# A change to a kernel

A Trainium2 kernel in raw Bass. Each change is traced through the code before it is run; then its result is given, and at the end why.

## The inputs

From the reference program:

~~~python
kernel_name = 'mk_prb_d1_jaxref_r4_e87aea'
_drawn_inputs = setup_inputs
def setup_inputs(seed: int=0):
    np.random.seed(seed)
    _w = jnp.asarray
    def _L0_attn_setup():
        import jax, jax.numpy as jnp
        import numpy as np
        B, S, D = (2, 512, 256)
        H = 16
        DK = 256
        DV = 256
        EPS = 1e-05
        key = jax.random.key(seed)
        k1, k2, k3, k4 = jax.random.split(key, 4)
        x = jax.random.normal(k1, (B, S, D), dtype=jnp.float32)
        Wq = jax.random.normal(k2, (DK, D), dtype=jnp.float32) * 0.02
        Wk = jax.random.normal(k3, (DK, D), dtype=jnp.float32) * 0.02
        Wv = jax.random.normal(k4, (DV, D), dtype=jnp.float32) * 0.02
        return {'x': x, 'Wq': Wq, 'Wk': Wk, 'Wv': Wv}
    _L0_attn_in = _L0_attn_setup()
    def _L0_ffn_setup():
        import jax, jax.numpy as jnp
        import numpy as np
        D_MODEL = 256
        HIDDEN = 1024
        NUM_EXPERTS = 8
        TOP_K = 2
        key = jax.random.key(seed)
        k_x, k_g, k_in, k_out = jax.random.split(key, 4)
        bound_in = 1.0 / HIDDEN
        bound_out = 1.0 / D_MODEL
        x = jax.random.normal(k_x, (2, 512, D_MODEL), dtype=jnp.float32)
        w_gate = jax.random.uniform(k_g, (NUM_EXPERTS, D_MODEL), dtype=jnp.float32, minval=-D_MODEL ** (-0.5), maxval=D_MODEL ** (-0.5))
        w_in = jax.random.uniform(k_in, (NUM_EXPERTS, HIDDEN, D_MODEL), dtype=jnp.float32, minval=-bound_in, maxval=bound_in)
        w_out = jax.random.uniform(k_out, (NUM_EXPERTS, D_MODEL, HIDDEN), dtype=jnp.float32, minval=-bound_out, maxval=bound_out)
        return {'x': x, 'w_gate': w_gate, 'w_in': w_in, 'w_out': w_out}
    _L0_ffn_in = _L0_ffn_setup()
    _d = {'L0_attn_x': _L0_attn_in['x'], 'L0_attn_Wq': _L0_attn_in['Wq'], 'L0_attn_Wk': _L0_attn_in['Wk'], 'L0_attn_Wv': _L0_attn_in['Wv'], 'L0_ffn_w_gate': _L0_ffn_in['w_gate'], 'L0_ffn_w_in': _L0_ffn_in['w_in'], 'L0_ffn_w_out': _L0_ffn_in['w_out']}
    _x0 = _d['L0_attn_x']
    _d['L0_attn_x'] = jax.random.normal(jax.random.fold_in(jax.random.key(seed), 1), (4, 1024, 256), dtype=_x0.dtype)
    del _x0
    return _d
def setup_inputs(seed=0):
    import zlib
    import numpy as np
    out = dict(_drawn_inputs(seed))
    spreads = {}
    factors = {'L0_attn_Wq': 8.0,
     'L0_attn_Wk': 8.0,
     'L0_attn_Wv': 8.0,
     'L0_ffn_w_gate': 22.411,
     'L0_ffn_w_in': 8.0,
     'L0_ffn_w_out': 8.0}
    for name, (base, spread) in spreads.items():
        noise = np.random.default_rng([zlib.crc32(name.encode()), seed]).standard_normal(out[name].shape)
        drawn = base * np.exp(spread * noise) if base else spread * noise
        out[name] = jnp.asarray(drawn.astype(out[name].dtype))
    for name, factor in factors.items():
        out[name] = (out[name] * factor).astype(out[name].dtype)
    return out
~~~

## The kernel

This version passes the check below. Parts that the changes do not touch are left out, as marked.

~~~python
import concourse.bass as bass
from concourse import mybir
from contextlib import ExitStack
FP32 = mybir.dt.float32
FP32R = mybir.dt.float32r
BF16 = mybir.dt.bfloat16
ALU = mybir.AluOpType
ACT = mybir.ActivationFunctionType
AX = mybir.AxisListType
P = 128
EPS = 1e-5
BIG = 3e38
def attention_and_experts(nc, x, wq_t, wk_t, wv_t, wg_t, w_in, w_out_t, out):
    BATCH, S, D = x.shape
    T = BATCH * S
    NT = T // P
    KT = D // P
    HEADS = 16
    DH = D // HEADS
    NB = HEADS * BATCH
    TB = T // NB
    G = D // DH
    POS = TB * G
    NKT = POS // P
    HALF = POS // 2
    TC = 4
    CH = TC * P
    NC = T // CH
    BC = CH // TB
    E, HID, _ = w_in.shape
    HU = HID // 2 // P
    VW = DH + 1
    TERMS_Q = (0, 1, 2, 0, 1, 0)
    TERMS_K = (0, 0, 0, 1, 1, 2)
    FR = DH * len(TERMS_Q)
    SR = FR + 3
    SLOTS = 4
    TPB = NT // BATCH
    x_v = x.rearrange("a (t p) d -> p (a t) d", p=P)
    out_v = out.rearrange("a (t p) d -> p (a t) d", p=P)
    qk_d = nc.dram_tensor("qk_d", [2, KT * P, T], FP32, kind="Internal").ap()
# ... lines 42 to 48 stand in the diff
        def sb(name, shape, dt=FP32):
            return ctx.enter_context(nc.sbuf_tensor(name, shape, dt))
        def sem(name, n=None):
            if n is None:
                return ctx.enter_context(nc.semaphore(name))
            return [ctx.enter_context(nc.semaphore(f"{name}{i}")) for i in range(n)]
        acc = sb("acc", [P, NT, D])
# ... lines 56 to 74 stand in the diff
        var = sb("var", [P, TC])
        veps = sb("veps", [P, TC])
        rstd = sb("rstd", [P, TC])
# ... lines 78 to 83 stand in the diff
        oh1 = sb("oh1", [P, NT, E])
        oh2 = sb("oh2", [P, NT, E])
        lm = sb("lm", [P, NT, E])
        gates = sb("gates", [P, NT, E])
        top1 = sb("top1", [P, NT])
        top2 = sb("top2", [P, NT])
        first = sb("first", [P, NT])
# ... lines 91 to 96 left out
        xttl = sb("xttl", [P, 2, KT, P], FP32R)
        wp = sb("wp", [P, 4, POS])
        win = [wp[:, 2 * s, :].rearrange("p (h d) -> p h d", h=HU) for s in range(2)]
# ... lines 100 to 106 stand in the diff
        kf = sb("kf", [SR, SLOTS, POS], BF16)
        vb = sb("vb", [P, 2, NKT, VW])
        negm = sb("negm", [P, 2, NKT])
        mrest = sb("mrest", [P, 2, NKT])
        mpart = sb("mpart", [P, 2, 32], BF16)
        mt32 = sb("mt32", [P, 2, 32], BF16)
        ot = sb("ot", [P, 4, 2, TB])
        rden = sb("rden", [P, 4, 4])
        att = sb("att", [P, D])
# ... lines 116 to 120 left out
        brstd = sb("brstd", [P, BATCH])
        bshift = sb("bshift", [P, BATCH])
        ps = ctx.enter_context(nc.psum_tensor("ps", [P, 8, 512], FP32))
# ... lines 124 to 130 stand in the diff
        PV_BANK = 6
        TR_BANK = 7
        w_small = sem("w_small")
# ... lines 134 to 137 left out
        mv_done = sem("mv_done")
        veps_done = sem("veps_done")
        rstd_done = sem("rstd_done")
# ... lines 141 to 160 stand in the diff
        gates_done = sem("gates_done")
        dq_in = sem("dq_in", 4)
        hi_done = sem("hi_done", 2)
# ... lines 164 to 167 left out
        w_in_s = sem("w_in_s", 2)
        first_half = sem("first_half")
        m_ready = sem("m_ready")
        mh_done = sem("mh_done")
        ml_done = sem("ml_done")
# ... lines 173 to 177 left out
        vb_in = sem("vb_in", 2)
# ... lines 179 to 198 left out
        o_out = sem("o_out", 2)
        def feature_loads(n):
            block_rows = bass.ds(n * DH, DH)
            for first_row, terms in ((0, 3), (3, 2), (5, 1)):
                rows = slice(first_row * DH, (first_row + terms) * DH)
# ... lines 204 to 209 stand in the diff
            def load_x(c, k, p):
                sp.wait_ge(x_in[p], 16 * k)
                sp.dma_start(acc[:, bass.ds(TC * c, TC), :], x_v[:, bass.ds(TC * c, TC), :]).then_inc(x_in[p], 16)
            def load_weights(e):
                for s in range(2):
                    if s == 0:
                        sp.wait_ge(first_half, e)
                    else:
                        sp.wait_ge(ml_done, KT * e)
                    rows = bass.ds(e * HID + s * HU * P, HU * P)
                    sp.dma_start(win[s], w_in.rearrange("e h d -> (e h) d")[rows, :]
                                 .rearrange("(p h) d -> p h d", h=HU)).then_inc(w_in_s[s], 16)
                    sp.dma_start(wout[s], w_out_t.rearrange("e h d -> (e h) d")[rows, :]
                                 .rearrange("(p h) d -> p h d", h=HU)).then_inc(w_in_s[s], 16)
            load_x(0, 0, 0)
# ... lines 225 to 234 stand in the diff
            with sp.Fori(0, NT // 2) as k:
                for p in range(2):
                    sp.wait_ge(y_ready[p], 4 * k)
                    for half, src in ((xtth, xth_d), (xttl, xtl_d)):
                        sp.dma_start(half[:, p].bitcast(FP32), src[:, :, bass.ds((2 * k + p) * P, P)]
                                     .rearrange("k p t -> p k t")).then_inc(xtt_in[p], 16)
            def features(n, slot):
# ... lines 242 to 249 stand in the diff
                sp.dma_start(max_d[par], mt32[:, par]).then_inc(mrow_out[par], 16)
                sp.wait_ge(mrow_out[par], 16 * (gen_slot + 1))
                for c in range(3):
                    sp.dma_start(qf[FR + c:FR + c + 1, slot, :].rearrange("o (t q r) -> o t q r", q=4, r=32),
                                 max_d[par].rearrange("(q c t) r -> c t q r", q=4, c=4)[c:c + 1]
                                 ).then_inc(mrow_in[slot], 16)
            max_rows(0, 0, 0, 0, 0)
            def step(i, u):
                n = SLOTS * i + u
                sp.wait_ge(pv_done[3], 2 * n)
# ... lines 260 to 263 left out
            def step_features(i, u):
                for h in range(2):
                    sp.wait_ge(st_ready[h], NKT * (SLOTS * i + u + 1))
                features(SLOTS * i + u + SLOTS, u)
            with sp.Fori(0, NB // SLOTS - 1) as i:
# ... lines 269 to 271 left out
            for u in range(SLOTS - 1):
                step(NB // SLOTS - 1, u)
            with sp.Fori(0, NC // 2) as k:
# ... lines 275 to 281 stand in the diff
        def _(pool):
            nc.gpsimd.memset(ident[:], 0.0).then_inc(const_step, 1)
            nc.gpsimd.memset(onesm[:], 1.0 / P).then_inc(const_step, 1)
            for value, tile in ((-0.5, mhalf), (EPS, epst), (0.0, zero)):
                nc.gpsimd.memset(tile[:], value).then_inc(const_step, 1)
            for e in range(E):
                nc.gpsimd.memset(rank[:, e:e + 1], float(E - e)).then_inc(const_step, 1)
            pool.wait_ge(const_step, 5 + E)
            nc.gpsimd.affine_select(out=ident[:], in_=ident[:], compare_op=ALU.not_equal, fill=1.0,
                                    base=0, pattern=[[-1, P]], channel_multiplier=1).then_inc(const_step, 1)
            with pool.Fori(0, NC // 2) as k:
                for p in range(2):
                    c = 2 * k + p
                    pool.wait_ge(mv_done, 2 * (c + 1))
                    nc.gpsimd.tensor_tensor(veps[:], var[:], epst[:, 0:TC], ALU.add).then_inc(veps_done, 1)
# ... lines 297 to 303 stand in the diff
                        pool.wait_ge(hi_done[f], 2 * k + p + 1)
                        nc.gpsimd.tensor_tensor(dq[p][f], dq[p][f], third[p][f][0], ALU.subtract).then_inc(r1_done[f], 1)
                    for f in range(2):
                        pool.wait_ge(mid_done[f], 2 * k + p + 1)
                        nc.gpsimd.tensor_tensor(third[p][f][2], dq[p][f], third[p][f][1],
                                                ALU.subtract).then_inc(lo_done[f], 1)
            def max_thirds(nth, par, gen):
# ... lines 311 to 313 left out
                c0, c1, c2 = (mpart[:, par, 8 * c:8 * c + 8] for c in range(3))
                nc.gpsimd.tensor_tensor(c0, negm[:, par], zero[:], ALU.add).then_inc(msplit, 1)
                pool.wait_ge(msplit, 4 * nth + 1)
                nc.gpsimd.tensor_tensor(mrest[:, par], negm[:, par], c0, ALU.subtract).then_inc(msplit, 1)
                pool.wait_ge(msplit, 4 * nth + 2)
                nc.gpsimd.tensor_tensor(c1, mrest[:, par], zero[:], ALU.add).then_inc(msplit, 1)
                pool.wait_ge(msplit, 4 * nth + 3)
                nc.gpsimd.tensor_tensor(c2, mrest[:, par], c1, ALU.subtract).then_inc(msplit, 1)
            def residual(pair):
                pool.wait_ge(norm_done, pair + 1)
                nc.gpsimd.tensor_tensor(xn[:, bass.ds(pair, 1), :].rearrange("p o d -> p (o d)"),
# ... lines 325 to 331 stand in the diff
                if residuals:
                    residual(j - 1)
                if maxima:
# ... lines 335 to 337 left out
            with pool.Fori(1, NB // 2 - 1) as j:
                pair_of_steps(j)
            pair_of_steps(NB // 2 - 1, maxima=False)
            residual(NB // 2 - 1)
            pool.wait_ge(fin_d, 6)
            nc.gpsimd.tensor_tensor(brstd[:], bvar[:], mhalf[:, 0:BATCH], ALU.pow).then_inc(fin_pool, 1)
        @block.scalar
# ... lines 345 to 372 stand in the diff
                    act.wait_ge(qk_ready, 4 * c + o + 1)
                    nc.scalar.copy(stage[:, o, :], ps[:, QK_BANK[o], :]).then_inc(qk_evac, 1)
# ... lines 375 to 398 stand in the diff
                    for b in range(BC):
                        act.dma_start(dq[p][f][b * DH:(b + 1) * DH].rearrange("d (g t) -> d g t", t=TB),
                                      qk_d[f].rearrange("(g d) t -> d g t", d=DH)
                                      [:, :, bass.ds(c * CH + b * TB, TB)]).then_inc(dq_in[2 * p + f], 16)
            def split_qk(c, p, gen):
                for f in range(2):
                    act.wait_ge(dq_in[2 * p + f], 16 * BC * (gen + 1))
                    nc.scalar.copy(third[p][f][0], dq[p][f]).then_inc(hi_done[f], 1)
                for f in range(2):
                    act.wait_ge(r1_done[f], c + 1)
                    nc.scalar.copy(third[p][f][1], dq[p][f]).then_inc(mid_done[f], 1)
                for f in range(2):
                    act.wait_ge(mid_done[f], c + 1)
                    act.wait_ge(lo_done[f], c + 1)
                    for r in range(3):
                        act.dma_start(third_d[f, r, bass.ds(c * P, P), :], third[p][f][r]
# ... lines 415 to 421 stand in the diff
            nc.scalar.activation(ex[:], gap[:], ACT.Exp).then_inc(gexp_done, 1)
            with act.Fori(0, NC // 2 - 1) as k:
                load_qk(2 * k + 1, 1, k)
# ... lines 425 to 427 left out
            load_qk(NC - 1, 1, NC // 2 - 1)
            split_qk(NC - 2, 0, NC // 2 - 1)
            split_qk(NC - 1, 1, NC // 2 - 1)
# ... lines 431 to 437 stand in the diff
            def exps(n, kt):
                for h in range(2):
                    act.wait_ge(pv_done[kt % 4], 2 * n + kt // 4)
                    act.wait_ge(st_ready[h], NKT * n + kt + 1)
                    nc.scalar.activation(wp[:, kt % 4, h * HALF:(h + 1) * HALF], ps[:, ST_BANK[h], :],
                                         ACT.Exp).then_inc(exp_done[h], 1)
            def pv_out_at(i, u):
# ... lines 445 to 447 left out
                nc.scalar.copy(ot[:, :, u % 2, :], ps[:, PV_BANK, 0:4 * TB].rearrange("p (g t) -> p g t", t=TB)
                               ).then_inc(pv_evac, 1)
            def step(i, u, before=True):
                for kt in range(NKT):
# ... lines 452 to 456 left out
            with act.Fori(1, NB // SLOTS) as i:
                for u in range(SLOTS):
                    step(i, u)
            pv_out_at(NB // SLOTS - 1, SLOTS - 1)
            act.wait_ge(fin_d, 7)
            with act.Fori(0, BATCH) as b:
                for p in range(2):
                    g = 2 * b + p
                    act.wait_ge(o_done, 2 * b)
                    nc.scalar.activation(xnc[:, p], xn[:, bass.ds(TC * g, TC), :], ACT.Identity,
                                         bias=bshift[:, bass.ds(b, 1)], scale=brstd[:, bass.ds(b, 1)]
# ... lines 468 to 474 stand in the diff
                    nc.vector.bn_stats(st[:, t, :], acc[:, bass.ds(TC * c + t, 1), :].rearrange("p o d -> p (o d)")
                                       ).then_inc(stats_done, 1)
                dve.wait_ge(stats_done, TC * (c + 1))
                nc.vector.tensor_tensor(part[:, 0], st[:, :, 1], st[:, :, 4], ALU.add).then_inc(part_done, 1)
                nc.vector.tensor_tensor(part[:, 1], st[:, :, 1], st[:, :, 4], ALU.subtract).then_inc(part_done, 1)
                nc.vector.tensor_tensor(part[:, 2], st[:, :, 2], st[:, :, 5], ALU.add).then_inc(part_done, 1)
                dve.wait_ge(part_done, 4 * c + 3)
                nc.vector.tensor_scalar(mean[:], part[:, 0], 0.5, None, ALU.mult).then_inc(mv_done, 1)
                nc.vector.scalar_tensor_tensor(out=part[:, 3], in0=part[:, 1], scalar=0.25, in1=part[:, 1],
                                               op0=ALU.mult, op1=ALU.mult).then_inc(part_done, 1)
                dve.wait_ge(part_done, 4 * c + 4)
                nc.vector.scalar_tensor_tensor(out=var[:], in0=part[:, 2], scalar=1.0 / D, in1=part[:, 3],
# ... lines 487 to 543 stand in the diff
                steps[0] += 1
# ... lines 545 to 551 stand in the diff
                g(nc.vector.tensor_tensor(eq[:], logits[:], wide(top), ALU.is_equal))
                g(nc.vector.tensor_tensor(eq[:], eq[:], rank[:].unsqueeze(1).to_broadcast([P, NT, E]), ALU.mult))
                g(nc.vector.reduce_max(first[:], eq[:], AX.X))
                g(nc.vector.tensor_tensor(onehot[:], eq[:], wide(first), ALU.is_equal))
            pick(lg, top1, oh1)
            g(nc.vector.scalar_tensor_tensor(out=lm[:], in0=oh1[:], scalar=-BIG, in1=lg[:], op0=ALU.mult, op1=ALU.add))
            pick(lm, top2, oh2)
            nc.vector.tensor_tensor(gap[:], top2[:], top1[:], ALU.subtract).then_inc(gap_done, 1)
            dve.wait_ge(gexp_done, 1)
            g(nc.vector.tensor_scalar(gs[:], ex[:], 1.0, None, ALU.add))
# ... lines 562 to 565 left out
            nc.vector.tensor_tensor(gates[:], lm[:], eq[:], ALU.add).then_inc(gates_done, 1)
            dve.wait_ge(gates_done, 1)
            with dve.Fori(0, NT // 2) as k:
                for p in range(2):
                    tile = acc[:, bass.ds(2 * k + p, 1), :].rearrange("p o d -> p (o d)")
                    for e in range(E):
                        if e % 2 == 0:
                            dve.wait_ge(y_ready[p], 4 * k + e // 2 + 1)
                        dve.wait_ge(ff_step[p], E * k + e)
                        nc.vector.scalar_tensor_tensor(
                            out=tile, in0=ps[:, 4 * p + e // 2, (e % 2) * D:(e % 2 + 1) * D],
                            scalar=gates[:, bass.ds(2 * k + p, 1), e:e + 1].rearrange("p o e -> p (o e)"),
                            in1=tile, op0=ALU.mult, op1=ALU.add).then_inc(ff_step[p], 1)
            dve.wait_ge(ff_step[1], E * NT // 2)
            nc.vector.memset(ps[:, PV_BANK, :], 0.0).then_inc(att_const, 1)
# ... lines 581 to 587 left out
            def max_transpose(nth, par, gen):
                dve.wait_ge(msplit, 4 * (nth + 1))
                dve.wait_ge(mrow_out[par], 16 * gen)
                nc.vector.transpose(mt32[:, par], mpart[:, par]).then_inc(mt_done, 1)
            o = ps[:, TR_BANK, :].rearrange("p (g c v) -> p g c v", g=4, c=4)
            def denominators(pair):
                dve.wait_ge(tr_done, pair + 1)
                nc.vector.reciprocal(rden[:], o[:, :, :, DH]).then_inc(rden_done, 1)
# ... lines 596 to 601 left out
            def statistics(pair):
                dve.wait_ge(y_done, pair + 1)
                nc.vector.bn_stats(ystat[:, bass.ds(pair, 1), :].rearrange("p o s -> p (o s)"),
                                   xn[:, bass.ds(pair, 1), :].rearrange("p o d -> p (o d)")).then_inc(ystat_done, 1)
# ... lines 606 to 629 left out
            last = NB // SLOTS - 1
            for u in range(SLOTS):
                step(last, u, pair=2 * last + u // 2 - 1, has_max=u < 2, has_rows=u < 3)
            denominators(NB // 2 - 1)
            normalise(NB // 2 - 1)
            statistics(NB // 2 - 1)
# ... lines 636 to 640 left out
            nc.vector.tensor_copy(bmean[:], ps[:, 0, 0:2 * BATCH].rearrange("p (b s) -> p b s", s=2)).then_inc(fin_d, 1)
            dve.wait_ge(fin_d, 2)
            nc.vector.tensor_tensor(dev2[:], bmv[:, :, 0], bmean[:, :, 0], ALU.subtract).then_inc(fin_d, 1)
# ... lines 644 to 646 left out
            nc.vector.tensor_tensor(bvar[:], bmean[:, :, 1], ps[:, 1, 0:BATCH], ALU.add).then_inc(fin_d, 1)
            dve.wait_ge(fin_d, 5)
            nc.vector.tensor_scalar(bvar[:], bvar[:], EPS, None, ALU.add).then_inc(fin_d, 1)
            dve.wait_ge(fin_pool, 1)
            nc.vector.scalar_tensor_tensor(out=bshift[:], in0=bmean[:, :, 0], scalar=-1.0, in1=brstd[:],
                                           op0=ALU.mult, op1=ALU.mult).then_inc(fin_d, 1)
            with dve.Fori(0, NC // 2) as k:
# ... lines 654 to 660 stand in the diff
            def transposes(c, k, p):
                pe.wait_ge(xn_done, TC * (c + 1))
                pe.wait_ge(xtl_done, KT * c)
                for kt in range(KT):
                    for t in range(TC):
                        last = nc.tensor.transpose(ps[:, XT_BANK[kt], t * P:(t + 1) * P],
                                                   xnc[:, p, t, kt * P:(kt + 1) * P], ident[:])
                    last.then_inc(xt_psum[p], 1)
            def project_qk(c, p):
                pe.wait_ge(xtl_done, KT * (c + 1))
                for o in range(4):
                    pe.wait_ge(qk_evac, 4 * c + o - 1 if o > 1 else 4 * c)
                    products = [(w, v, kt) for w, v in ((wqkh, xth), (wqkh, xtl), (wqkl, xth)) for kt in range(KT)]
                    for i, (w, v, kt) in enumerate(products):
# ... lines 675 to 741 stand in the diff
                    pe.wait_ge(ff_step[p], E * k)
                    for j in range(E // 2):
                        products = [(v, m, kt) for kt in range(KT) for v, m in ((xtth, mth), (xtth, mtl), (xttl, mth))]
                        for i, (v, m, kt) in enumerate(products):
                            last = nc.tensor.matmul(ps[:, 4 * p + j, :], v[:, p, kt, :],
                                                    m[:, kt, 2 * j:2 * j + 2, :].rearrange("p e d -> p (e d)"),
                                                    start=i == 0, stop=i == len(products) - 1)
                        last.then_inc(y_ready[p], 1)
            def max_scores(i, u, n, qt):
# ... lines 751 to 753 left out
                for h in range(2):
                    last = nc.tensor.matmul(ps[:, MAX_BANK[qt % 2] + h, :], qf[0:FR, u, qt * P:(qt + 1) * P],
                                            kf[0:FR, u, h * HALF:(h + 1) * HALF], start=True, stop=True)
                last.then_inc(max_ready[qt % 2], 1)
            def scores(i, u, n, kt):
                if kt == 0:
                    pe.wait_ge(mrow_in[u], 48 * (i + 1))
                for h in range(2):
                    pe.wait_ge(exp_done[h], NKT * n + kt)
                    nc.tensor.matmul(ps[:, ST_BANK[h], :], kf[0:SR, u, kt * P:(kt + 1) * P],
                                     qf[0:SR, u, h * HALF:(h + 1) * HALF], start=True, stop=True
# ... lines 765 to 771 stand in the diff
                for j in range(4):
                    last = nc.tensor.matmul(ps[32 * j:32 * j + VW, PV_BANK, 0:POS // 4], vb[:, par, kt, :],
                                            wp[:, kt % 4, j * (POS // 4):(j + 1) * (POS // 4)],
                                            start=kt == 0, stop=kt == NKT - 1, tile_position=(0, 32 * j))
                last.then_inc(pv_done[kt % 4], 1)
            def to_token_rows(pair):
                pe.wait_ge(pv_evac, 2 * pair + 2)
                pe.wait_ge(norm_done, pair)
                for g in range(4):
                    last = nc.tensor.transpose(ps[:, TR_BANK, g * P:(g + 1) * P],
                                               ot[:, g].rearrange("p b t -> p (b t)"), ident[:])
                last.then_inc(tr_done, 1)
            def step(i, u, pair=None, before=True, has_max=True):
                n = SLOTS * i + u
                for kt in range(0, NKT, 2):
# ... lines 787 to 791 left out
                    for t in (kt - 2, kt - 1):
                        if kt:
                            sum_values(n, u % 2, 2 * i + u // 2, t)
                        elif before:
                            sum_values(n - 1, (u - 1) % 2, 2 * i + (u - 1) // 2, NKT + t)
                    if kt == 2 and pair is not None:
                        to_token_rows(pair)
            for p in range(2):
                pe.wait_ge(ff_step[p], E * NT // 2)
# ... lines 801 to 820 left out
            nc.tensor.matmul(ps[:, 1, 0:BATCH], onesm[:], dev2[:], start=True, stop=True).then_inc(fin_pe, 1)
# ... lines 822 to 846 left out
~~~

## The check

Each version is built for the chip and then run in the instruction-level simulator with its race detector on. The run must end, and the outputs must be finite and agree with the reference within bounds. A version can fail by a data race, a semaphore race, a deadlock, NaN or inf, wrong values, a read of memory that it has not written, or a refusal by the build. The simulator fills memory that was never written with NaN and refuses most reads of bytes that still belong to an earlier tile.

## Change 1, to the kernel above

~~~diff
--- before.py
+++ after.py
@@ -42,7 +42,7 @@
     third_d = nc.dram_tensor("third_d", [2, 3, NB * DH, POS], BF16, kind="Internal").ap()
     xth_d = nc.dram_tensor("xth_d", [KT, P, T], FP32, kind="Internal").ap()
     xtl_d = nc.dram_tensor("xtl_d", [KT, P, T], FP32, kind="Internal").ap()
-    v_d = nc.dram_tensor("v_d", [P, NB, NKT, VW], FP32, kind="Internal").ap()
+    v_d = nc.dram_tensor("v_d", [T, 2, NKT * VW], FP32, kind="Internal").ap()
     max_d = nc.dram_tensor("max_d", [2, P, 32], BF16, kind="Internal").ap()
     ctx = ExitStack()
     with ctx:
@@ -56,19 +56,17 @@
         xn = sb("xn", [P, NT, D])
         mth = sb("mth", [P, KT, E, D], FP32R)
         mtl = sb("mtl", [P, KT, E, D], FP32R)
-        wqk = sb("wqk", [P, 2, KT, D])
         wqkh = sb("wqkh", [P, 2, KT, D], FP32R)
         wqkl = sb("wqkl", [P, 2, KT, D], FP32R)
-        wv = sb("wv", [P, KT, D])
-        wg = sb("wg", [P, KT, E])
+        wvgh = sb("wvgh", [P, KT, D + E], FP32R)
+        wvgl = sb("wvgl", [P, KT, D + E], FP32R)
         ident = sb("ident", [P, P])
         onesm = sb("onesm", [P, P])
         xnc = sb("xnc", [P, 2, TC, D])
-        xtc = sb("xtc", [P, 2, KT, CH])
         xth = sb("xth", [P, 2, KT, CH], FP32R)
         xtl = sb("xtl", [P, 2, KT, CH], FP32R)
         stage = sb("stage", [P, 2 * KT, CH])
-        vstage = sb("vstage", [P, BC, NKT, VW])
+        vstage = sb("vstage", [P, TC, 2, NKT, VW])
         st = sb("st", [P, TC, 6])
         part = sb("part", [P, 4, TC])
         mean = sb("mean", [P, TC])
@@ -78,6 +76,9 @@
         mhalf = sb("mhalf", [P, 8])
         epst = sb("epst", [P, 8])
         zero = sb("zero", [P, 8])
+        spare = sb("spare", [P, 2, TC, D])
+        wqk = spare[:, 0].rearrange("p (f k) d -> p f k d", f=2)
+        wvg = spare[:, 1].rearrange("p t d -> p (t d)")[:, 0:KT * (D + E)].rearrange("p (k o) -> p k o", k=KT)
         lg = sb("lg", [P, NT, E])
         rank = sb("rank", [P, E])
         eq = sb("eq", [P, NT, E])
@@ -100,7 +101,7 @@
         wout = [wp[:, 2 * s + 1, :].rearrange("p (h d) -> p h d", h=HU) for s in range(2)]
         dq = [[stage[:, 2 * f:2 * f + 2, :].rearrange("p k t -> p (k t)") for f in range(2)],
               [xnc[:, f].rearrange("p t d -> p (t d)") for f in range(2)]]
-        room = [wp[:, i, :] for i in range(4)] + [xtc[:, i].rearrange("p k t -> p (k t)") for i in range(2)]
+        room = [wp[:, i, :] for i in range(4)] + [spare[:, i].rearrange("p t d -> p (t d)") for i in range(2)]
         room = [r.bitcast(BF16)[:, h * POS:(h + 1) * POS] for r in room for h in range(2)]
         third = [[room[6 * p + 3 * f:6 * p + 3 * f + 3] for f in range(2)] for p in range(2)]
         qf = sb("qf", [SR, SLOTS, POS], BF16)
@@ -124,7 +125,6 @@
         XT_BANK = (0, 1)
         QK_BANK = (2, 3, 2, 3)
         V_BANK = (5, 6)
-        G_BANK = 7
         M_BANK = (4, 7)
         MAX_BANK = (0, 2)
         ST_BANK = (4, 5)
@@ -141,20 +141,19 @@
         xn_done = sem("xn_done")
         xn_saved = sem("xn_saved", 2)
         xt_psum = sem("xt_psum", 2)
-        xt_evac = sem("xt_evac")
         xth_done = sem("xth_done")
         xtl_done = sem("xtl_done")
-        wqk_split = sem("wqk_split")
+        w_hi = sem("w_hi")
+        w_lo = sem("w_lo")
         xt_stored = sem("xt_stored", 2)
         qk_ready = sem("qk_ready")
         qk_evac = sem("qk_evac")
         stage_out = sem("stage_out")
         v_ready = sem("v_ready", 2)
-        v_evac = sem("v_evac")
+        v_evac = sem("v_evac", 2)
         ones_done = sem("ones_done")
         v_stored = sem("v_stored")
-        lg_ready = sem("lg_ready")
-        lg_evac = sem("lg_evac")
+        lg_evac = sem("lg_evac", 2)
         gate_step = sem("gate_step")
         gap_done = sem("gap_done")
         gexp_done = sem("gexp_done")
@@ -204,6 +203,10 @@
                 yield qf, rows, third_d[0, 0:terms, block_rows, :]
                 yield kf, rows, third_d[1, first_row // 2 if terms < 3 else 0, block_rows, :
                                         ].unsqueeze(0).to_broadcast([terms, DH, POS])
+        def value_loads(n, par):
+            for o in range(2):
+                yield (vb[o * TB:(o + 1) * TB, par].rearrange("p k v -> p (k v)"),
+                       v_d[bass.ds(n * TB, TB), o, :])
         block = ctx.enter_context(nc.Block())
         @block.sync
         def _(sp):
@@ -225,10 +228,10 @@
             load_weights(0)
             load_x(1, 0, 1)
             with sp.Fori(1, NC // 2) as k:
+                load_x(2 * k, k, 0)
                 load_weights(2 * k - 1)
-                load_x(2 * k, k, 0)
+                load_x(2 * k + 1, k, 1)
                 load_weights(2 * k)
-                load_x(2 * k + 1, k, 1)
             load_weights(E - 1)
             for p in range(2):
                 sp.wait_ge(xt_stored[p], 32 * NC // 2)
@@ -242,8 +245,8 @@
                 for dst, rows, source in feature_loads(n):
                     sp.dma_start(dst[rows, slot, :], source).then_inc(feat_in[slot], 16)
             def values(n, par):
-                sp.dma_start(vb[:, par], v_d[:, bass.ds(n, 1)].rearrange("p b k v -> p (b k) v")
-                             ).then_inc(vb_in[par], 16)
+                for dst, source in value_loads(n, par):
+                    sp.dma_start(dst, source).then_inc(vb_in[par], 16)
             def max_rows(slot, par, nth, gen_in, gen_slot):
                 sp.wait_ge(mt_done, nth + 1)
                 sp.wait_ge(mrow_in[(slot + 2) % SLOTS], 16 * gen_in)
@@ -275,7 +278,7 @@
                 for p in range(2):
                     sp.wait_ge(o_done, 2 * k + p + 1)
                     sp.dma_start(out_v[:, bass.ds(TC * (2 * k + p), TC), :],
-                                 xtc[:, p].rearrange("p k (t d) -> p (k t) d", d=D)).then_inc(o_out[p], 16)
+                                 spare[:, p]).then_inc(o_out[p], 16)
             for p in range(2):
                 sp.wait_ge(o_out[p], 16 * NC // 2)
         @block.gpsimd
@@ -297,7 +300,9 @@
                     pool.wait_ge(veps_done, c + 1)
                     nc.gpsimd.tensor_tensor(rstd[:], veps[:], mhalf[:, 0:TC], ALU.pow).then_inc(rstd_done, 1)
                     pool.wait_ge(xn_done, TC * (c + 1))
-                    pool.dma_start(xn[:, bass.ds(TC * c, TC), :], xnc[:, p]).then_inc(xn_saved[p], 16)
+                    nc.gpsimd.tensor_tensor(xn[:, bass.ds(TC * c, TC), :], xnc[:, p],
+                                            zero[:, 0:TC].unsqueeze(2).to_broadcast([P, TC, D]),
+                                            ALU.add).then_inc(xn_saved[p], 1)
             with pool.Fori(0, NC // 2) as k:
                 for p in range(2):
                     for f in range(2):
@@ -325,7 +330,7 @@
                                         xn[:, bass.ds(pair, 1), :].rearrange("p o d -> p (o d)"),
                                         att[:], ALU.add).then_inc(y_done, 1)
             for p in range(2):
-                pool.wait_ge(xn_saved[p], 16 * NC // 2)
+                pool.wait_ge(xn_saved[p], NC // 2)
             max_thirds(0, 0, 0)
             max_thirds(1, 1, 0)
             def pair_of_steps(j, residuals=True, maxima=True):
@@ -345,28 +350,28 @@
         def _(act):
             act.dma_start(wqk[:, 0], wq_t.rearrange("(k p) o -> p k o", p=P)).then_inc(w_small, 16)
             act.dma_start(wqk[:, 1], wk_t.rearrange("(k p) o -> p k o", p=P)).then_inc(w_small, 16)
-            act.dma_start(wv[:], wv_t.rearrange("(k p) o -> p k o", p=P)).then_inc(w_small, 16)
-            act.dma_start(wg[:], wg_t.rearrange("(k p) e -> p k e", p=P)).then_inc(w_small, 16)
+            act.dma_start(wvg[:, :, 0:D], wv_t.rearrange("(k p) o -> p k o", p=P)).then_inc(w_small, 16)
+            act.dma_start(wvg[:, :, D:D + E], wg_t.rearrange("(k p) e -> p k e", p=P)).then_inc(w_small, 16)
             act.wait_ge(w_small, 64)
-            nc.scalar.copy(wqkh[:], wqk[:]).then_inc(wqk_split, 1)
+            nc.scalar.copy(wqkh[:], wqk).then_inc(w_hi, 1)
+            nc.scalar.copy(wvgh[:], wvg).then_inc(w_hi, 1)
             def m_out(e):
                 for dh in range(KT):
                     act.wait_ge(m_ready, KT * e + dh + 1)
                     nc.scalar.copy(mth[:, dh, bass.ds(e, 1), :].rearrange("p o d -> p (o d)"),
-                                   ps[:, M_BANK[dh], D:2 * D]).then_inc(mh_done, 1)
-            def xt_out(c, k, p):
-                act.wait_ge(v_ready[p], 2 * k)
+                                   ps[:, M_BANK[dh], 0:D]).then_inc(mh_done, 1)
+            def xt_out(c, k, p, first=False):
+                if not first:
+                    act.wait_ge(v_ready[1], 2 * (c - 1))
                 act.wait_ge(xt_stored[p], 32 * k)
                 for kt in range(KT):
                     act.wait_ge(xt_psum[p], KT * k + kt + 1)
                     nc.scalar.copy(xth[:, p, kt, :], ps[:, XT_BANK[kt], :]).then_inc(xth_done, 1)
-                    nc.scalar.copy(xtc[:, p, kt, :], ps[:, XT_BANK[kt], :]).then_inc(xt_evac, 1)
-                act.wait_ge(xth_done, KT * (c + 1))
-                act.dma_start(xth_d[:, :, bass.ds(c * CH, CH)].rearrange("k p t -> p k t"),
-                              xth[:, p].bitcast(FP32)).then_inc(xt_stored[p], 16)
-                act.wait_ge(xtl_done, KT * (c + 1))
-                act.dma_start(xtl_d[:, :, bass.ds(c * CH, CH)].rearrange("k p t -> p k t"),
-                              xtl[:, p].bitcast(FP32)).then_inc(xt_stored[p], 16)
+            def xt_store(c, p):
+                for done, half, dst in ((xth_done, xth, xth_d), (xtl_done, xtl, xtl_d)):
+                    act.wait_ge(done, KT * (c + 1))
+                    act.dma_start(dst[:, :, bass.ds(c * CH, CH)].rearrange("k p t -> p k t"),
+                                  half[:, p].bitcast(FP32)).then_inc(xt_stored[p], 16)
             def qk_out(c):
                 act.wait_ge(stage_out, 16 * c)
                 for o in range(4):
@@ -375,24 +380,38 @@
                 act.wait_ge(qk_evac, 4 * (c + 1))
                 act.dma_start(qk_d.rearrange("f (k p) t -> p (f k) t", p=P)[:, :, bass.ds(c * CH, CH)],
                               stage[:]).then_inc(stage_out, 16)
+            def v_out(c, t):
+                if t == 0:
+                    act.wait_ge(v_stored, 16 * c)
+                act.wait_ge(v_ready[t % 2], 2 * c + t // 2 + 1)
+                nc.scalar.copy(vstage[:, t, :, :, 0:DH], ps[:, V_BANK[t % 2], 0:D]
+                               .rearrange("p (k o d) -> p o k d", o=2, d=DH)).then_inc(v_evac[t % 2], 1)
             def v_store(c):
-                act.wait_ge(v_evac, 2 * (c + 1))
+                for h in range(2):
+                    act.wait_ge(v_evac[h], 2 * (c + 1))
                 act.wait_ge(ones_done, 1)
-                act.dma_start(v_d[:, bass.ds(BC * c, BC)], vstage[:]).then_inc(v_stored, 16)
+                act.dma_start(v_d[bass.ds(c * CH, CH)].rearrange("(t p) o f -> p t (o f)", p=P),
+                              vstage[:].rearrange("p t o k v -> p t (o k v)")).then_inc(v_stored, 16)
+            def chunk(c, following=None):
+                qk_out(c)
+                v_out(c, 0)
+                v_out(c, 1)
+                if following:
+                    xt_out(c + 1, *following)
+                v_out(c, 2)
+                v_out(c, 3)
+                v_store(c)
+                if following:
+                    xt_store(c + 1, following[1])
+                    m_out(c + 1)
+            xt_out(0, 0, 0, first=True)
             m_out(0)
-            xt_out(0, 0, 0)
+            xt_store(0, 0)
             with act.Fori(0, NC // 2 - 1) as k:
                 for p in range(2):
-                    qk_out(2 * k + p)
-                    xt_out(2 * k + p + 1, k + p, 1 - p)
-                    v_store(2 * k + p)
-                    m_out(2 * k + p + 1)
-            qk_out(NC - 2)
-            xt_out(NC - 1, NC // 2 - 1, 1)
-            v_store(NC - 2)
-            m_out(NC - 1)
-            qk_out(NC - 1)
-            v_store(NC - 1)
+                    chunk(2 * k + p, (k + p, 1 - p))
+            chunk(NC - 2, (NC // 2 - 1, 1))
+            chunk(NC - 1)
             def load_qk(c, p, gen):
                 for f in range(2):
                     act.wait_ge(third_out[2 * p + f], 48 * gen)
@@ -415,7 +434,7 @@
                                       ).then_inc(third_out[2 * p + f], 16)
             act.wait_ge(stage_out, 16 * NC)
             for p in range(2):
-                act.wait_ge(xn_saved[p], 16 * NC // 2)
+                act.wait_ge(xn_saved[p], NC // 2)
             act.wait_ge(ml_done, KT * E)
             load_qk(0, 0, 0)
             act.wait_ge(gap_done, 1)
@@ -431,7 +450,8 @@
             for s in third_out:
                 act.wait_ge(s, 48 * NC // 2)
             act.wait_ge(v_stored, 16 * NC)
-            act.dma_start(vb[:, 0], v_d[:, 0]).then_inc(vb_in[0], 16)
+            for dst, source in value_loads(0, 0):
+                act.dma_start(dst, source).then_inc(vb_in[0], 16)
             for n in range(SLOTS):
                 for dst, rows, source in feature_loads(n):
                     act.dma_start(dst[rows, n, :], source).then_inc(feat_in[n], 16)
@@ -468,7 +488,7 @@
                                          ).then_inc(z_done, 1)
         @block.vector
         def _(dve):
-            nc.vector.memset(vstage[:, :, :, DH:VW], 1.0).then_inc(ones_done, 1)
+            nc.vector.memset(vstage[:, :, :, :, DH:VW], 1.0).then_inc(ones_done, 1)
             def layernorm(c, k, p):
                 dve.wait_ge(x_in[p], 16 * (k + 1))
                 for t in range(TC):
@@ -487,57 +507,55 @@
                                                op0=ALU.mult, op1=ALU.add).then_inc(mv_done, 1)
                 dve.wait_ge(rstd_done, c + 1)
                 dve.wait_ge(xt_psum[p], KT * k)
-                dve.wait_ge(xn_saved[p], 16 * k)
+                dve.wait_ge(xn_saved[p], k)
                 for t in range(TC):
                     nc.vector.tensor_scalar(xnc[:, p, t, :], acc[:, bass.ds(TC * c + t, 1), :].rearrange("p o d -> p (o d)"),
                                             mean[:, t:t + 1], rstd[:, t:t + 1], ALU.subtract, ALU.mult).then_inc(xn_done, 1)
                 dve.wait_ge(xn_done, TC * (c + 1))
-            def logits_out(c):
-                dve.wait_ge(lg_ready, c + 1)
-                nc.vector.tensor_copy(lg[:, bass.ds(TC * c, TC), :],
-                                      ps[:, G_BANK, 0:TC * E].rearrange("p (t e) -> p t e", e=E)).then_inc(lg_evac, 1)
-            def v_out(c, k, p):
-                dve.wait_ge(v_stored, 16 * c)
-                for h in range(2):
-                    dve.wait_ge(v_ready[p], 2 * k + h + 1)
-                    nc.vector.tensor_copy(vstage[:, 4 * h:4 * h + 4, :, 0:DH],
-                                          ps[:, V_BANK[h], :].rearrange("p (b k d) -> p b k d", b=4, k=NKT)
-                                          ).then_inc(v_evac, 1)
-            def lo_halves(c, k, p):
-                dve.wait_ge(v_ready[p], 2 * k)
+            def logits_out(c, t):
+                dve.wait_ge(v_ready[t % 2], 2 * c + t // 2 + 1)
+                nc.vector.tensor_copy(lg[:, bass.ds(TC * c + t, 1), :].rearrange("p o e -> p (o e)"),
+                                      ps[:, V_BANK[t % 2], D:D + E]).then_inc(lg_evac[t % 2], 1)
+            def lo_halves(c, k, p, first=False):
+                if not first:
+                    dve.wait_ge(v_ready[1], 2 * (c - 1))
                 dve.wait_ge(xt_stored[p], 32 * k)
                 for kt in range(KT):
-                    dve.wait_ge(xt_evac, KT * c + kt + 1)
+                    dve.wait_ge(xth_done, KT * c + kt + 1)
                     nc.vector.tensor_tensor(xtl[:, p, kt, :], ps[:, XT_BANK[kt], :],
                                             xth[:, p, kt, :].bitcast(FP32), ALU.subtract).then_inc(xtl_done, 1)
             def m_lo(e):
                 for dh in range(KT):
                     dve.wait_ge(mh_done, KT * e + dh + 1)
                     nc.vector.tensor_tensor(mtl[:, dh, bass.ds(e, 1), :].rearrange("p o d -> p (o d)"),
-                                            ps[:, M_BANK[dh], D:2 * D],
+                                            ps[:, M_BANK[dh], 0:D],
                                             mth[:, dh, bass.ds(e, 1), :].rearrange("p o d -> p (o d)").bitcast(FP32),
                                             ALU.subtract).then_inc(ml_done, 1)
-            dve.wait_ge(wqk_split, 1)
-            nc.vector.tensor_tensor(wqkl[:], wqk[:], wqkh[:].bitcast(FP32), ALU.subtract).then_inc(wqk_split, 1)
+            def chunk(c, following=None, second=None):
+                logits_out(c, 0)
+                logits_out(c, 1)
+                if following:
+                    lo_halves(c + 1, *following)
+                logits_out(c, 2)
+                logits_out(c, 3)
+                if second:
+                    layernorm(c + 2, *second)
+                if following:
+                    m_lo(c + 1)
+            layernorm(0, 0, 0)
+            dve.wait_ge(w_hi, 2)
+            nc.vector.tensor_tensor(wqkl[:], wqk, wqkh[:].bitcast(FP32), ALU.subtract).then_inc(w_lo, 1)
+            nc.vector.tensor_tensor(wvgl[:], wvg, wvgh[:].bitcast(FP32), ALU.subtract).then_inc(w_lo, 1)
+            lo_halves(0, 0, 0, first=True)
+            layernorm(1, 0, 1)
+            m_lo(0)
             nc.vector.memset(kf[FR:SR, :, :], 1.0).then_inc(att_const, 1)
             nc.vector.memset(mpart[:], 0.0).then_inc(att_const, 1)
-            layernorm(0, 0, 0)
-            m_lo(0)
-            lo_halves(0, 0, 0)
             with dve.Fori(0, NC // 2 - 1) as k:
                 for p in range(2):
-                    layernorm(2 * k + p + 1, k + p, 1 - p)
-                    lo_halves(2 * k + p + 1, k + p, 1 - p)
-                    logits_out(2 * k + p)
-                    v_out(2 * k + p, k, p)
-                    m_lo(2 * k + p + 1)
-            layernorm(NC - 1, NC // 2 - 1, 1)
-            lo_halves(NC - 1, NC // 2 - 1, 1)
-            logits_out(NC - 2)
-            v_out(NC - 2, NC // 2 - 1, 0)
-            m_lo(NC - 1)
-            logits_out(NC - 1)
-            v_out(NC - 1, NC // 2 - 1, 1)
+                    chunk(2 * k + p, (k + p, 1 - p), (k + 1, p))
+            chunk(NC - 2, (NC // 2 - 1, 1))
+            chunk(NC - 1)
             steps = [0]
             def g(instruction):
                 instruction.then_inc(gate_step, 1)
@@ -545,7 +563,8 @@
                 dve.wait_ge(gate_step, steps[0])
             def wide(a):
                 return a[:].unsqueeze(2).to_broadcast([P, NT, E])
-            dve.wait_ge(lg_evac, NC)
+            for h in range(2):
+                dve.wait_ge(lg_evac[h], 2 * NC)
             dve.wait_ge(const_step, 6 + E)
             def pick(logits, top, onehot):
                 g(nc.vector.reduce_max(top[:], logits[:], AX.X))
@@ -654,7 +673,7 @@
                 for p in range(2):
                     dve.wait_ge(z_done, 2 * k + p + 1)
                     dve.wait_ge(o_out[p], 16 * k)
-                    nc.vector.tensor_tensor(xtc[:, p].rearrange("p k (t d) -> p (k t) d", d=D), xnc[:, p],
+                    nc.vector.tensor_tensor(spare[:, p], xnc[:, p],
                                             acc[:, bass.ds(TC * (2 * k + p), TC), :], ALU.add).then_inc(o_done, 1)
         @block.tensor
         def _(pe):
@@ -675,67 +694,54 @@
                         last = nc.tensor.matmul(ps[:, QK_BANK[o], :], w[:, o // 2, kt, (o % 2) * P:(o % 2 + 1) * P],
                                                 v[:, p, kt, :], start=i == 0, stop=i == len(products) - 1)
                     last.then_inc(qk_ready, 1)
-            def project_v(c, p):
-                pe.wait_ge(v_evac, 2 * c)
-                for h in range(2):
-                    for b in range(4):
-                        for par in range(2):
-                            for kt in range(KT):
-                                w = wv[:, kt, :].rearrange("p (g o d) -> p o g d", o=2, d=DH)[:, par]
-                                last = nc.tensor.matmul(
-                                    ps[par * TB:(par + 1) * TB, V_BANK[h], b * P:(b + 1) * P],
-                                    xtc[:, p, kt, (4 * h + b) * TB:(4 * h + b + 1) * TB], w,
-                                    start=kt == 0, stop=kt == KT - 1, tile_position=(0, par * TB))
-                    last.then_inc(v_ready[p], 1)
-            def logits(c, p):
-                pe.wait_ge(xt_evac, KT * (c + 1))
-                pe.wait_ge(lg_evac, c)
-                pe.wait_ge(ml_done, KT * (c + 1))
-                for t in range(TC):
-                    for kt in range(KT):
-                        last = nc.tensor.matmul(ps[:, G_BANK, t * E:(t + 1) * E], xtc[:, p, kt, t * P:(t + 1) * P],
-                                                wg[:, kt, :], start=kt == 0, stop=kt == KT - 1)
-                last.then_inc(lg_ready, 1)
-            def expert_product(e):
-                pe.wait_ge(ml_done, KT * e)
-                pe.wait_ge(lg_evac, e)
-                for s in range(2):
-                    pe.wait_ge(w_in_s[s], 32 * (e + 1))
-                    for dh in range(KT):
-                        for h in range(HU):
-                            last = nc.tensor.matmul(ps[:, M_BANK[dh], D:2 * D], win[s][:, h, dh * P:(dh + 1) * P],
-                                                    wout[s][:, h, :], start=s == 0 and h == 0,
-                                                    stop=s == 1 and h == HU - 1)
-                        if s == 1:
-                            last.then_inc(m_ready, 1)
-                        elif dh == KT - 1:
-                            last.then_inc(first_half, 1)
-            expert_product(0)
+            def project_v(c, p, t):
+                bank = V_BANK[t % 2]
+                pe.wait_ge(v_evac[t % 2], 2 * c + t // 2)
+                pe.wait_ge(lg_evac[t % 2], 2 * c + t // 2)
+                products = [(x_t, w, kt) for kt in range(KT) for x_t, w in ((xth, wvgh), (xth, wvgl), (xtl, wvgh))]
+                for i, (x_t, w, kt) in enumerate(products):
+                    last = nc.tensor.matmul(ps[:, bank, 0:D + E], x_t[:, p, kt, t * P:(t + 1) * P], w[:, kt, :],
+                                            start=i == 0, stop=i == len(products) - 1)
+                last.then_inc(v_ready[t % 2], 1)
+            def expert_product(e, s):
+                if s == 0:
+                    pe.wait_ge(ml_done, KT * e)
+                pe.wait_ge(w_in_s[s], 32 * (e + 1))
+                for dh in range(KT):
+                    for h in range(HU):
+                        last = nc.tensor.matmul(ps[:, M_BANK[dh], 0:D], win[s][:, h, dh * P:(dh + 1) * P],
+                                                wout[s][:, h, :], start=s == 0 and h == 0,
+                                                stop=s == 1 and h == HU - 1)
+                    if s == 1:
+                        last.then_inc(m_ready, 1)
+                    elif dh == KT - 1:
+                        last.then_inc(first_half, 1)
+            def chunk(c, p, k_next=None):
+                project_qk(c, p)
+                project_v(c, p, 0)
+                project_v(c, p, 1)
+                if k_next is not None:
+                    transposes(c + 1, k_next, 1 - p)
+                project_v(c, p, 2)
+                project_v(c, p, 3)
+                if k_next is not None:
+                    expert_product(c + 1, 0)
+                    expert_product(c + 1, 1)
+            expert_product(0, 0)
             pe.wait_ge(const_step, 6 + E)
             transposes(0, 0, 0)
-            pe.wait_ge(w_small, 64)
-            pe.wait_ge(wqk_split, 2)
+            expert_product(0, 1)
+            pe.wait_ge(w_lo, 2)
             with pe.Fori(0, NC // 2 - 1) as k:
                 for p in range(2):
-                    c = 2 * k + p
-                    project_qk(c, p)
-                    transposes(c + 1, k + p, 1 - p)
-                    logits(c, p)
-                    project_v(c, p)
-                    expert_product(c + 1)
-            for p in range(2):
-                c = NC - 2 + p
-                project_qk(c, p)
-                if p == 0:
-                    transposes(c + 1, NC // 2 - 1, 1)
-                logits(c, p)
-                project_v(c, p)
-                if p == 0:
-                    expert_product(c + 1)
+                    chunk(2 * k + p, p, k + p)
+            chunk(NC - 2, 0, NC // 2 - 1)
+            chunk(NC - 1, 1)
             pe.wait_ge(ml_done, KT * E)
             pe.wait_ge(qk_evac, 4 * NC)
-            pe.wait_ge(v_evac, 2 * NC)
-            pe.wait_ge(lg_evac, NC)
+            for h in range(2):
+                pe.wait_ge(v_evac[h], 2 * NC)
+                pe.wait_ge(lg_evac[h], 2 * NC)
             with pe.Fori(0, NT // 2) as k:
                 for p in range(2):
                     pe.wait_ge(xtt_in[p], 32 * (k + 1))
@@ -765,7 +771,7 @@
                                      ).then_inc(st_ready[h], 1)
             def sum_values(n, par, gen, kt):
                 if kt == 0:
-                    pe.wait_ge(vb_in[par], 16 * (gen + 1))
+                    pe.wait_ge(vb_in[par], 32 * (gen + 1))
                     pe.wait_ge(pv_evac, n)
                 for h in range(2):
                     pe.wait_ge(exp_done[h], NKT * n + kt + 1)
~~~

### Trace

1. The hunks in order.
 - `v_d` becomes `[T, 2, NKT * VW]`.
 - `wqk`, `wv`, `wg` and `xtc` go; `wvgh`, `wvgl` and `spare` come; `vstage` becomes `[P, TC, 2, NKT, VW]`.
 - `wqk` and `wvg` become views of `spare`; `room` uses `spare`.
 - `G_BANK` is dropped. Semaphores: `w_hi`, `w_lo` new; `v_evac`, `lg_evac` become pairs; `xt_evac`, `wqk_split`, `lg_ready` go.
 - `value_loads` splits a value load into two DMAs. SP: `load_x` moves ahead of `load_weights`.
 - GpSimd: the `xn` save becomes a `tensor_tensor`, counts 16 to 1.
 - ACT: new `xt_out`, `xt_store`, `v_out`, `chunk`; `m_out` reads columns 0:D.
 - DVE: `logits_out` per tile, `lo_halves` on `xth_done`, layernorm two chunks ahead.
 - PE: one V+gate product per token tile in banks 5 and 6; `expert_product` split by `s`; the `vb_in` wait becomes 32 per generation.

2. Sizes. T=4096, NT=32, KT=2, NB=64, TB=64, POS=1024, NKT=8, CH=512, NC=8, E=8, VW=17. Removed per partition: 4096+2048+64+8192=14400 bytes. Added: 2·2112+8192=12416. `vstage` stays 4352. SBUF shrinks. `wvg` needs 2·264=528 of 1024 floats. The V output is 264 fp32 columns, 1056 bytes, inside a 2 KiB bank.

3. Is the V layout the same? The old weights `"p (g o d) -> p o g d"` put feature (2g+o)·16+d at partition o·64+t, slot g. The new copy reads `"p (k o d) -> p o k d"` into `vstage[:, t, :, :, 0:DH]`. The store maps token t·128+p to row c·512+t·128+p. `value_loads` brings rows n·64.. with index o to partitions o·64... These are identical bytes. The ones columns travel along, because each row is 17 wide and is stored whole.

4. Are the ones ordered against the ACT copies? They touch different columns, and `v_out(0,0)` needs `v_ready[0]`, which follows PE's `w_lo` ≥ 2, incremented by DVE after the memset. `v_store` also waits `ones_done`. Closed.

5. Weights. ACT waits `w_small` 64, then writes `wqkh` and `wvgh`, `w_hi` = 2. DVE waits `w_hi` 2 and writes both low parts, `w_lo` = 2. PE waits 2 before projecting. Every name has a writer before its first read. `spare` is reused by `third[1]` (rooms 8 to 11) only after ACT passes `ml_done` 16, far behind those reads.

6. X halves. For c+1=2, `xt_out(2, 1, 0)` waits `v_ready[1]` ≥ 2 and `xt_stored[0]` ≥ 32. `v_ready[1]` reaches 2 at chunk 0, t=3. The Trainium skill's tensor engine page says matmuls complete in program order, so all reads of slot 0 are done. For c+1=7: `v_ready[1]` ≥ 12, chunks 0 to 5, and `xt_stored[1]` ≥ 96. For c+1=1 slot 1 is fresh. `lo_halves` uses the same waits plus `xth_done`, so DVE reads an XT bank after ACT has read that one. `transposes(c+1)` waits `xtl_done` 2(c+1), covering both readers. Closed.

7. V banks. `project_v(c, p, 2)` waits `v_evac[0]` and `lg_evac[0]` ≥ 2c+1; t=0 waits 2c. ACT's t=0 copy and DVE's t=0 copy supply exactly those. At the end both pairs reach 16 = 2·NC. PE never overwrites or shares a bank with a pending reader.

8. Can ACT and DVE read the same V bank together? ACT reads `ps[:, V_BANK[t % 2], 0:D]` and DVE reads `D:D + E` after the same `v_ready` count, and no semaphore orders one against the other. ACT has `qk_out` first, but that is only timing. The Trainium skill's PSUM page counts unsynchronised ACT and DVE reads of one bank and quadrant as a collision on the chip. Both accesses are reads of disjoint columns, so no byte is contested; whether the detector counts two reads as a bank conflict is not settled by the printed lines. This place stays open.

9. Layernorm schedule. Layernorms 0 and 1 run before the loop; chunks 0 to 5 run 2 to 7. `layernorm(2, 1, 0)` waits `xt_psum[0]` ≥ 2, `xn_saved[0]` ≥ 1, both from chunk 0. `layernorm(7, 3, 1)` waits 6 and 3, met by chunks 1, 3 and 5. GpSimd produces `rstd_done` in order.

10. Deadlock over weights? SP at k=1: `load_x(2)`; `load_weights(1)` wants `first_half` 1 and `ml_done` 2, both from before the loops; `load_x(3)`; `load_weights(2)` wants `ml_done` 4 from `m_lo(1)` in chunk 0, behind `layernorm(2)`, whose data was queued earlier. At k=3 `load_x(7)` follows `load_weights(5)`, wanting `ml_done` 10 from `m_lo(4)` in chunk 3, while layernorm 7 runs in chunk 5. No cycle.

11. Start-up. PE: `expert_product(0, 0)`, transposes, `expert_product(0, 1)`. The open sums sit in banks 4 and 7; transposes use 0 and 1, so written bits survive. ACT's `xt_out(0)` comes before `m_out(0)`; DVE's `lo_halves(0)`, `layernorm(1)`, `m_lo(0)` need nothing later than these.

12. GpSimd save. `zero[:, 0:TC]` broadcasts to `[P, 4, 256]`; `zero` is set under `const_step`, and all operands are in SBUF, legal for that engine. Per parity four increments, matching the waits of `NC // 2`. `xnc` is reused only after them.

13. `vb_in`. Each generation adds 32, first from ACT, later from SP, and PE waits 32·(gen+1). ACT's load stands behind `v_stored` 128. The next same-parity load follows `pv_done`, so generations do not mix.

14. Precision. Gate logits become high·high, high·low and low·high in FP32R, the form already used for Q and K. The dropped low·low term is tiny; a flipped top-2 pick is unlikely but possible.

15. Forecast. Counts, layout, space and waits close. The riskiest new access is the pair of reads in banks 5 and 6; PE's double wait on `v_evac` and `lg_evac` closes every write against them, leaving only read beside read. If the detector counts that, the failure is a bank conflict; otherwise a pass is expected, which is narrowly the more likely outcome.

Verdict before the run: it passes the check (chance of passing: 60 in 100).

### Result

The version failed with a data race.

~~~text
PsumBankConflict: PSUM bank conflict (core 0): Activation READ(ps) and the earlier DVE READ(ps) both use PSUM bank 5, partitions 0-31, and nothing orders them: the earlier instruction is DVE instruction #38 and engine Activation is only synchronized with DVE instructions through #19.
Prior Instruction I-2008 : DVE TensorCopy out=[dt.float32@lg_set:R[DVE_tmp_2015][[256, 128], [1, 8]]] in=[dt.float32@ps_set+2816:[[4096, 128], [1, 8]]]  update:S[lg_evac0]++1
Current Instruction I-769 : ACT TensorCopy wait:S[v_ready0]>=R[Activation_tmp_766] out=[dt.float32@vstage_set:[[1088, 128], [17, 16], [1, 16]]] in=[dt.float32@ps_set+2560:[[4096, 128], [16, 2], [32, 8], [1, 16]]]  update:S[v_evac0]++1
~~~

## Trying a fix

Step 8 left this open: the message pairs DVE #38, reading bank 5 at columns 256 to 263 (`lg_evac0`), with ACT's `v_out` copy (`v_evac0`). ACT knows DVE only through #19. `logits_out` must also wait for `v_evac`, at every `t`, which covers bank 6.

~~~diff
--- before.py
+++ after.py
@@ -515,4 +515,5 @@
             def logits_out(c, t):
                 dve.wait_ge(v_ready[t % 2], 2 * c + t // 2 + 1)
+                dve.wait_ge(v_evac[t % 2], 2 * c + t // 2 + 1)
                 nc.vector.tensor_copy(lg[:, bass.ds(TC * c + t, 1), :].rearrange("p o e -> p (o e)"),
                                       ps[:, V_BANK[t % 2], D:D + E]).then_inc(lg_evac[t % 2], 1)
~~~

DVE now reads each V bank after ACT's copy. ACT's next read there follows PE's `v_ready`, which follows `lg_evac`, so both directions close. No cycle appears: ACT reaches `v_out(c, 2)` through `xt_out(c + 1)`, which needs only earlier layernorms and low halves. The XT and M banks already order ACT before DVE. The remaining risk is a hidden fault in the left-out lines, or a flipped gate pick; a pass is likely. Chance of passing: 82 in 100.

The patched version passed the check.

The pass confirms that the wait on `v_evac` orders each pair of V-bank reads, with no deadlock; the patched version was not run on a chip. This cures the fault. It gives up the overlap of the two copies of one tile and makes the `v_ready` wait in `logits_out` redundant. The forecast's "needs only earlier layernorms and low halves" is too narrow: PE's earlier `project_v` calls also wait for `lg_evac`, so earlier logits copies count too.

## Why change 1 failed

The deciding rule, shown by the message and stated by the Trainium skill's PSUM page, is that two engines may not touch one bank × quadrant unordered, disjoint columns and two reads included. Before the change both copies ran on DVE, and the logits lay in `G_BANK = 7`, which they shared with `M_BANK[1]` but not with V, so only DVE read the V banks while the projections ran.

On a chip, the PSUM page reports that ScalarE and VectorE reads that overlap raise `PSUM_COLLISION` and mostly return wrong data. Harm follows whenever the two copies overlap in time; that was not run here.

The trace in hindsight. Step 8 found the exact pair and noted that no semaphore orders it, then left the place open: "whether the detector counts two reads as a bank conflict is not settled". It fell back on the point that no byte was contested, although the PSUM page it cited makes bank × quadrant the unit and includes reads against reads, and the stated check includes a race detector. Step 15 then wrote that "waits close", which is false between these two readers, and weighed an unordered, chip-level collision as less likely than a pass, which does not follow from step 8.

Step 7's waits on `v_evac` and `lg_evac` are correct, but they order PE against each reader, not the two reads of one tile against each other.

The flipped top-2 pick that step 14 called possible was not what failed here: the patched version keeps the same three-term product and its outputs were within bounds.

To carry over. When a change packs two results into one PSUM bank and lets ScalarE and VectorE each read their part in the same quadrants, look for waits that order the two reads, directly or through another engine; a shared wait on the matmul and disjoint columns do not order them.
